# A change to a kernel

A Trainium2 kernel in raw Bass. Each change is traced through the code before it is run; then its result is given, and at the end why.

## The inputs

From the reference program:

~~~python
kernel_name = 'mk_lm_tower_d1_tok_ids512_r4_483175'
~~~

The reference program's inputs, by name, type and shape:

~~~text
x: int32 [2, 1024]
L0_tok_emb_table: float32 [125, 128]
L0_tok_conv_w: float32 [128, 4, 2]
L0_attn_Wq: float32 [512, 128]
L0_attn_Wk: float32 [512, 128]
L0_attn_Wv: float32 [512, 128]
L0_attn_Wo: float32 [128, 512]
L0_ffn_ln_g: float32 [128]
L0_ffn_ln_b: float32 [128]
L0_ffn_attn_w: float32 [128, 128]
L0_ffn_attn_b: float32 [128]
L0_ffn_gate_w: float32 [8, 128]
L0_ffn_fc1_w: float32 [8, 512, 128]
L0_ffn_fc1_b: float32 [8, 512]
L0_ffn_fc2_w: float32 [8, 128, 512]
L0_ffn_fc2_b: float32 [8, 128]
L0_ffn_next_w: float32 [128, 128]
L0_ffn_next_b: float32 [128]
~~~

## The kernel

This version passes the check below. Parts that the changes do not touch are left out, as marked.

~~~python
from contextlib import ExitStack
import concourse.bass as bass
from concourse import mybir
F32 = mybir.dt.float32
F32R = mybir.dt.float32r
I32 = mybir.dt.int32
ALU = mybir.AluOpType
ACT = mybir.ActivationFunctionType
AX = mybir.AxisListType
C = 128
B, S = 2, 1024
HEADS, D = 8, 64
PAIRS = HEADS // 2
STEPS = B * PAIRS
CHUNK = 128
NCH = B * S // CHUNK
KCH = S // CHUNK
GROUP = 4
NG = NCH // GROUP
E, HID = 8, 512
HC = HID // 128
DUOS = B * E // 2
TAPS = 2
EPS = 1e-5
SCALE = float(D) ** -0.5
BANK = 512
SLOTS = 3
UNITS = 2 * KCH
PARTS = KCH
TILES = KCH
CONV_BANK = (0, 1, 6, 7)
MAXES = [(v, qc, keys) for v in range(STEPS) for qc in range(KCH) for keys in range(2)]
AHEAD = 12
ROW_COUNT = 16 * 2 * GROUP
WARM_START = 7
IDS_BANK = (4, 5, 6, 7)
VOCAB_ROWS = 128
EARLY_EXPERTS, LATE_EXPERTS = range(4), range(4, E)
LATE_FEATURES = ("features",)
PROLOGUE = ([("k", 0), ("q", 0)] + [("max", *m) for m in MAXES[:6]] + [LATE_FEATURES]
            + [("max", *m) for m in MAXES[6:AHEAD]])
VALUES_BEHIND = {("q", 0): (0, 1), ("max", *MAXES[2]): (2, 3, 4, 5), ("max", *MAXES[5]): (6, 7),
                 ("max", *MAXES[7]): (8, 9, 10, 11), ("max", *MAXES[10]): (12, 13, 14, 15)}
EXP_TABLE_BEHIND = ("max", *MAXES[6])
FFN_ITEMS = {(STEPS - 1, 0): [("wo",)], (STEPS - 1, 3): [("nt",)], (STEPS - 1, 5): [("xa",)], (STEPS - 1, 6): [("last den", 0)]}
PREFILLED = (2, 4, 6)
UNFILLED = ((0, 2, 0), (STEPS - 1, 4, 0), (STEPS - 1, 4, 1))
def units_of(s, part):
    return [(s, 2 * (part % 4) + i, part // 4) for i in range(2)]
def beside_values(s, part):
    items = []
    if part == 0 and s + 1 < STEPS:
        items += [("k", s + 1), ("q", s + 1)]
    if part == 3 and s > 0:
        items.append(("den", s - 1))
    return items + FFN_ITEMS.get((s, part), [])
def part_items(s, part):
    maxes = [("max", *m) for m in MAXES[AHEAD + 2 * (s * PARTS + part):][:2]]
    items = maxes[:1]
    items += [("exp", *u) for u in units_of(s, part)] + maxes[1:]
    beside = beside_values(s, part)
    items += beside
    if part % 4 < 3:
        items.append(("fill", *units_of(s, part + 1)[0]))
    if s > 0 or part > 0:
        items += [("pv", *u) for u in units_of(*divmod(s * PARTS + part - 1, PARTS))]
    if part == 0 and s > 0:
        items.append(("o", s - 1, 1))
    if part == 4:
        items += [("o", s, 0)] * (s + 1 < STEPS) + [("inv", s - 1)] * (s > 0)
    if s == STEPS - 1 and part in (1, 2, 3):
        items.append(("norms", part))
    return items
def step_items(s):
    items = [item for part in range(PARTS) for item in part_items(s, part)]
    if s == STEPS - 1:
        items += [("join",)] + [("pv", *u) for u in units_of(s, PARTS - 1)] + [("hidden",), ("last den", 1)]
    return items
NO_SLOT = ("join", "hidden", "pv", "o", "inv", "norms", "fill")
def numbered(items, first):
    n = first
    for item in items:
        if item[0] in NO_SLOT:
            yield item, None
        else:
            yield item, n
            n += 1
STEP_ITEMS = [step_items(s) for s in range(STEPS)]
FIRST = [len(PROLOGUE)]
for items_of_step in STEP_ITEMS:
    FIRST.append(FIRST[-1] + len([i for i in items_of_step if i[0] not in NO_SLOT]))
ALL_ITEMS = PROLOGUE + [i for items_of_step in STEP_ITEMS for i in items_of_step if i[0] not in NO_SLOT]
FIRST_SLOT, LATE_SLOT, SUMS_SLOT = ((FIRST[-1] - 3 + i) % SLOTS for i in range(3))
def unit(s, kc, half):
    return s * UNITS + half * KCH + kc
WHOLE_SLOT = ("exp", "max", "k", "q")
FILLED = [item[1:] for n, item in enumerate(ALL_ITEMS)
          if item[0] == "exp" and item[2] in PREFILLED and item[1:] not in UNFILLED and ALL_ITEMS[n - SLOTS][0] in WHOLE_SLOT]
def filled_up_to(turn):
    return len([u for u in FILLED if 2 * u[0] + u[2] <= turn])
def tile_added(s, kc):
    return s // 2 * (KCH - 1) + (kc - 1 if kc > 1 else kc + 1)
def sums_made(s, half):
    return s // 2 * (KCH - 1) + (KCH - 3 if (s, half) == (STEPS - 1, 1) else KCH - 1)
def build(nc, x, tables, w_in, wo_in, small_in, next_b, fc_in, out):
    VOCAB = VOCAB_ROWS
    with ExitStack() as ctx:
        def sem(name):
            return ctx.enter_context(nc.semaphore(name))
        def sb(name, shape, dt=F32, scope=ctx):
            return scope.enter_context(nc.sbuf_tensor(name, shape, dt))
        slots = [ctx.enter_context(nc.psum_tensor(f"slot{i}", [128, 2 * BANK], F32)) for i in range(SLOTS)]
        acc_o = ctx.enter_context(nc.psum_tensor("acc_o", [128, 2 * BANK], F32))
        def bank(k):
            t = slots[k // 2] if k < 2 * SLOTS else acc_o
            return t[:, (k % 2) * BANK:(k % 2 + 1) * BANK]
        ident = sb("ident", [128, 128])
# ... lines 118 to 122 left out
        table_warmer = sb("table_warmer", [128, 2])
        woT = sb("woT", [128, PAIRS, C])
        small = sb("small", [128, 2 * C + 43])
        next_b_row = sb("next_b_row", [128, C])
# ... lines 127 to 139 left out
        with ExitStack() as att:
# ... lines 141 to 146 left out
            def operands(p, scope):
                return [sb(f"{name}{p}", [128, S], F32R, scope) for name in ("q_round", "q_rest", "k_round", "k_rest", "max_rows_of")]
# ... lines 149 to 154 left out
            with ExitStack() as early:
                xR = sb("xR", [C, B * S], F32R, early)
                xL = sb("xL", [C, B * S], F32R, early)
                q_round, q_rest, k_round, k_rest, max_rows_of = zip(operands(0, early), odd_operands)
                wR = sb("wR", [C, 2, PAIRS, 2 * D], F32R, early)
                wL = sb("wL", [C, 2, PAIRS, 2 * D], F32R, early)
            fc_late = sb("fc_late", [128, E - len(EARLY_EXPERTS), 2, HC, C], F32, att)
            xaT = sb("xaT", [C, B * S], F32, att)
# ... lines 163 to 174 left out
        PAD = 2 * NCH * C
        onehot = flat[:, PAD:PAD + B * (S + 1)].rearrange("p (b n) -> p b n", b=B)
        ids_rows = residual[0:NG, 0:GROUP, :].rearrange("p t c -> p (t c)")
        ids_whole, row_select = xL[0:NG, 0:BANK], xL[0:NG, BANK:BANK + NG]
        vflat = v_all[:, :, :, :].rearrange("p s k d -> p (s k d)")
# ... lines 180 to 182 left out
        def expert(e):
            return fc_early[:, e] if e in EARLY_EXPERTS else fc_late[:, e - LATE_EXPERTS[0]]
# ... lines 185 to 195 left out
        conv_filled, h0_made, residual_made = sem("conv_filled"), sem("h0_made"), sem("residual_made")
        xt_filled, x_rounded, x_rest = sem("xt_filled"), sem("x_rounded"), sem("x_rest")
        v_filled, v_sb = sem("v_filled"), sem("v_sb")
        x_stats, x_aggr, x_std, x_rstd, x_normed = (sem(n) for n in ("x_stats", "x_aggr", "x_std", "x_rstd", "x_normed"))
# ... lines 200 to 230 left out
        def release(item):
# ... lines 232 to 234 left out
            if kind in "qk":
                return split, 2 * item[1] + (1 if kind == "k" else 2)
            if kind == "max":
                return maxed, MAXES.index(item[1:]) + 1
            if kind == "features":
                return x_rest, NG
            if kind == "wo":
                return h1_made, 2
            if kind == "nt":
                return normT_made, 1
            if kind == "xa":
                return xa_made, 2
            return (inverted, STEPS + item[1]) if kind == "last den" else (den_copied, item[1] + 1)
        def head_rows(h):
            return slice(h * D, (h + 1) * D)
        last_pair = sums[STEPS % 2][0]
        duo_slots, late_slot = (slots[FIRST_SLOT], slots[SUMS_SLOT]), slots[LATE_SLOT]
        rows_dram = nc.dram_tensor("rows_scratch", [2, 2, BANK], F32, kind="Internal").ap()
        inv_dram = nc.dram_tensor("inv_scratch", [128, 2 * S // 128], F32, kind="Internal").ap()
# ... lines 254 to 256 left out
        def _(sp):
# ... lines 258 to 263 left out
            def spread(s):
                sp.wait_ge(den_copied, s + 1)
                sp.dma_start(den_flat[:, :], den_sb[0:128:32, :]).then_inc(den_spread, 16)
                sp.wait_ge(inverted, s + 1)
                sp.dma_start(inv_dram[:, :], inv_flat[:, :]).then_inc(inv_stored, 16)
                sp.wait_ge(inv_stored, s * 16 + 16)
                if s > 0:
                    sp.wait_ge(normalised, s)
                for h in range(2):
                    sp.dma_start(inv_sb[h * D:(h + 1) * D, :],
                                 inv_dram[h * 64:(h + 1) * 64, :].rearrange("(a p) n -> a (p n)", a=1)
                                 .partition_broadcast(D).rearrange("p a n -> p (a n)")).then_inc(inv_loaded, 16)
            def max_rows(v, half):
                i = 2 * v + half
                if i > 0:
                    sp.wait_ge(max_joined, GROUP + i)
                if i > 0:
                    sp.wait_ge(rows_loaded, ROW_COUNT * i)
                for c in range(GROUP):
                    qc = half * GROUP + c
                    if i == 0:
                        sp.wait_ge(max_joined, c + 1)
# ... lines 286 to 297 left out
            def load_experts(which, loaded):
                for e in which:
                    sp.dma_start(expert(e), fc_in[e]).then_inc(loaded, 16)
# ... lines 301 to 303 left out
            for s in range(STEPS):
                max_rows(s, 1)
                if s > 0:
                    spread(s - 1)
                if s + 1 < STEPS:
                    max_rows(s + 1, 0)
                if s == PAIRS:
                    sp.wait_ge(pv_done, unit(PAIRS, 0, 0))
                if s in (PAIRS, PAIRS + 1):
                    load_experts(early[s % PAIRS * 2:][:2], fc_loaded[0])
                elif s == STEPS - 2:
                    sp.wait_ge(split, 2 * STEPS)
                    load_experts(late[:2], fc_loaded[1])
            load_experts(late[2:], fc_loaded[1])
            for d in range(DUOS):
                if d < DUOS - 1:
                    sp.wait_ge(out_made, d + 1)
                else:
                    sp.wait_ge(last_out_made, 1)
                sp.dma_start(out_d[d // (DUOS // B), d % (DUOS // B)], out_sb[d % 2]).then_inc(out_stored[d % 2], 16)
            for stored in out_stored:
                sp.wait_ge(stored, 16 * DUOS // 2)
        @block.tensor
        def _(pe):
            def keep_warm(count, to):
                for _ in range(count):
                    pe.matmul(to[:, 0:128], ident[:, :], ident[:, :], start=True, stop=True)
            pe.wait_ge(consts_made, 1)
            keep_warm(WARM_START, bank(2))
            pe.wait_ge(ids_made, 1)
            for g in range(NG):
                pe.matmul(bank(IDS_BANK[g]), row_select[:, g:g + 1].broadcast_to([NG, 128]), ids_whole,
                          start=True, stop=True).then_inc(ids_spread, 1)
            pe.wait_ge(tables_loaded, 16)
            pe.matmul(bank(3)[:, 0:TAPS * C], embT, convT, start=True, stop=True).then_inc(folded_ready, 1)
            def conv(b):
                for g in range(b * NG // B, (b + 1) * NG // B):
                    pe.wait_ge(onehot_made, (g + 2) if b == 0 else NG + 1)
                    for j in range(GROUP):
                        c0 = (g * GROUP + j) * CHUNK - b * S
                        for t in range(TAPS):
                            last = pe.matmul(bank(CONV_BANK[g])[:, j * C:(j + 1) * C], onehot[:, b, c0 + t:c0 + t + CHUNK],
                                             folded[:, t * C:(t + 1) * C], start=(t == 0), stop=(t == TAPS - 1))
                    last.then_inc(conv_filled, 1)
            pe.wait_ge(folded_sb, 1)
            conv(0)
            conv(1)
            def x_to_features(g, to):
                for j in range(GROUP):
                    last = pe.transpose(to[:, j * CHUNK:(j + 1) * CHUNK], x1[:, g * GROUP + j, :], ident[:, :])
                return last
            def values(t):
                if t == 0:
                    pe.wait_ge(wv_rest, 1)
                    pe.wait_ge(h0_made, NG)
                elif t == KCH:
                    pe.wait_ge(x_rest, NG)
                if t >= 2:
                    pe.wait_ge(v_sb, t - 1)
                rows = slice(t * CHUNK, (t + 1) * CHUNK)
                for i, (xs, ws) in enumerate(((xR, wvR), (xL, wvR), (xR, wvL))):
                    last = pe.matmul(bank(6 + t % 2), xs[:, rows], ws[:, :], start=(i == 0), stop=(i == 2))
                last.then_inc(v_filled, 1)
            for g in range(NG // B):
                pe.wait_ge(x_normed, GROUP * (g + 1))
                x_to_features(g, bank(CONV_BANK[g])).then_inc(xt_filled, 1)
            def prep_item(item, slot):
                kind = item[0]
                if kind != "features":
                    v = item[1]
                    p = v % 2
                if kind in "qk":
                    w = "qk".index(kind)
                    for half in range(2):
                        if v == 0 and kind == "k":
                            pe.wait_ge(x_rest, half + 1)
                        cols = slice(v // PAIRS * S + half * BANK, v // PAIRS * S + (half + 1) * BANK)
                        for i, (ws, xs) in enumerate(((wR, xR), (wL, xR), (wR, xL))):
                            last = pe.matmul(slot[:, half * BANK:(half + 1) * BANK], ws[:, w, v % PAIRS, :], xs[:, cols],
                                             start=(i == 0), stop=(i == 2))
                elif kind == "features":
                    pe.wait_ge(x_late_normed, 1)
                    for g in range(NG // B, NG):
                        last = x_to_features(g, slot[:, g % (NG // B) * BANK:(g % (NG // B) + 1) * BANK])
                else:
                    _, _, qc, half = item
                    if qc == 0 and half == 0:
                        pe.wait_ge(rounded, 2 * v + 2)
                    for h in range(2):
                        last = pe.matmul(slot[:, h * BANK:(h + 1) * BANK],
                                         q_round[p][head_rows(h), qc * CHUNK:(qc + 1) * CHUNK],
                                         k_round[p][head_rows(h), half * BANK:(half + 1) * BANK], start=True, stop=True)
                last.then_inc(filled, 1)
            def wo_half(b, half, slot):
                for j in range(half * GROUP, (half + 1) * GROUP):
                    for r in range(PAIRS):
                        last = pe.matmul(slot[:, j * C:(j + 1) * C], attn_out[:, b * PAIRS + r, j * CHUNK:(j + 1) * CHUNK],
                                         woT[:, r, :], start=(r == 0), stop=(r == PAIRS - 1))
                return last
            def norm_transposed(b, slot):
                pe.wait_ge(n2_made, KCH * (b + 1))
                for j in range(KCH):
                    last = pe.transpose(slot[:, j * CHUNK:(j + 1) * CHUNK], normed2[:, j, :], ident[:, :])
                return last
            def xa_half(b, half, slot):
                cols = slice(half * BANK, (half + 1) * BANK)
                if half == 0:
                    pe.wait_ge(normT_made, b + 1)
                    pe.wait_ge(n1_made, KCH * (b + 1))
                pe.matmul(slot[:, cols], attn_wT, normT[:, cols], start=True, stop=False, skip_group_check=True)
                for j in range(half * GROUP, (half + 1) * GROUP):
                    last = pe.matmul(slot[:, j * CHUNK:(j + 1) * CHUNK], h1n[:, j, :], ident[:, :],
                                     start=False, stop=True, skip_group_check=True)
                return last
            def ffn_item(item, slot):
                kind = item[0]
                if kind == "wo":
                    pe.wait_ge(normalised, PAIRS)
                    pe.wait_ge(wo_loaded, 16)
                    wo_half(0, 0, slot)
                    last = wo_half(0, 1, slot)
                elif kind == "nt":
                    last = norm_transposed(0, slot)
                else:
                    pe.wait_ge(small_loaded, 32)
                    xa_half(0, 0, slot)
                    last = xa_half(0, 1, slot)
                last.then_inc(filled, 1)
            def scores(item, slot):
                _, s, kc, half = item
                p, keys, cols = s % 2, slice(kc * CHUNK, (kc + 1) * CHUNK), slice(half * BANK, (half + 1) * BANK)
                if kc == 0 and half == 0:
                    pe.wait_ge(split, 2 * s + 2)
                terms = [(k_round[p], q_round[p]), (k_round[p], q_rest[p]), (k_rest[p], q_round[p])]
                ahead = item[1:] in FILLED
                if not ahead:
                    terms.append((minus_rows, max_rows_of[p]))
                for i, (ks, qs) in enumerate(terms):
                    if i == 3 and kc == 0:
                        pe.wait_ge(rows_loaded, ROW_COUNT * (2 * s + half + 1))
                    for h in range(2):
                        stationary = ks[head_rows(h), :] if i == 3 else ks[head_rows(h), keys]
                        last = pe.matmul(slot[:, h * BANK:(h + 1) * BANK], stationary, qs[head_rows(h), cols],
                                         start=(i == 0 and not ahead), stop=(i == len(terms) - 1), skip_group_check=ahead)
                last.then_inc(filled, 1)
            def weigh_values(item):
                _, s, kc, half = item
                cols = slice(half * BANK, (half + 1) * BANK)
                pe.wait_ge(exped, unit(s, kc, half) + 1)
                if kc == 0 and s > 0:
                    pe.wait_ge(o_copied, 2 * s - 1 + half)
                for h in range(2):
                    last = pe.matmul(acc_o[head_rows(h), cols], v_all[:, s, kc, head_rows(h)],
                                     probs[unit(s, kc, half) % TILES][:, h, :], start=(kc == 0), stop=(kc == KCH - 1))
                last.then_inc(pv_done, 1)
            def denominators(s, slot):
                for half in range(2):
                    pe.wait_ge(summed[s % 2][half], sums_made(s, half))
                for half in range(2):
                    for h in range(2):
                        quad = 32 * (2 * h + half)
                        last = pe.matmul(slot[quad:quad + 32, 0:BANK], ones[:, 0:32], sums[s % 2][half][:, h, :], start=True, stop=True)
                last.then_inc(filled, 1)
            def last_denominators(half, slot):
                s = STEPS - 1
                parts = [sums[s % 2][half]]
                pe.wait_ge(summed[s % 2][half], sums_made(s, half))
                if half == 1:
                    pe.wait_ge(joined, 1)
                    parts.append(last_pair)
                for h in range(2):
                    for i, part in enumerate(parts):
                        last = pe.matmul(slot[head_rows(h), 0:BANK], ones[:, :], part[:, h, :],
                                         start=(i == 0), stop=(i == len(parts) - 1))
                last.then_inc(filled, 1)
            def hidden(d):
                if d == 0:
# ... lines 481 to 483 left out
                    pe.wait_ge(xa_made, 2)
                elif d == 1:
                    pe.wait_ge(inverted, STEPS + 1)
                elif d in (DUOS // B, DUOS // B + DUOS // B // 2):
                    pe.wait_ge(xa_made, 2 + 1 + (d > DUOS // B))
                if d >= 2:
                    pe.wait_ge(hid_made, 2 * HC * (d - 1))
                slot = duo_slots[d % 2][:, :].rearrange("p (e r n) -> p e r n", e=2, r=HC)
                for i in range(2):
                    b, e = d // (DUOS // B), d % (DUOS // B) * 2 + i
                    toks = slice(b * S + e * CHUNK, b * S + (e + 1) * CHUNK)
                    for r in range(HC):
                        last = pe.matmul(slot[:, i, r], expert(e)[:, 0, r, :], xaT[:, toks], start=True, stop=True)
                last.then_inc(hid_filled, 1)
            def second(d):
                pe.wait_ge(hid_made, 2 * HC * (d + 1))
                if d >= 2:
                    pe.wait_ge(z_biased, d - 1)
                for i in range(2):
                    e = d % (DUOS // B) * 2 + i
                    o = (d % 2) * BANK + i * CHUNK
                    for r in range(HC):
                        last = pe.matmul(acc_o[:, o:o + CHUNK], expert(e)[:, 1, r, :], hidT[d % 2][:, i, r, :],
                                         start=(r == 0), stop=(r == HC - 1))
                last.then_inc(y_filled, 1)
            def third(d):
                pe.wait_ge(y_made, d + 1)
                for i in range(2):
                    o = (d % 2) * BANK + 2 * CHUNK + i * C
                    last = pe.matmul(acc_o[:, o:o + C], yT[d % 2][:, i * CHUNK:(i + 1) * CHUNK], next_wT,
                                     start=True, stop=True)
                last.then_inc(z_filled, 1)
            for n, item in enumerate(PROLOGUE):
                if n < 2:
                    pe.wait_ge(w_rest, n + 1)
# ... lines 519 to 524 left out
            for s in range(STEPS):
                for item, n in numbered(STEP_ITEMS[s], FIRST[s]):
                    if item[0] == "pv":
                        weigh_values(item)
                    elif item[0] == "hidden":
                        hidden(0)
                    if n is None:
                        continue
                    slot = slots[n % SLOTS]
                    if item[0] == "exp" and item[1:] in FILLED:
                        pe.wait_ge(filled_in, FILLED.index(item[1:]) + 1)
                    else:
                        pe.wait_ge(*release(ALL_ITEMS[n - SLOTS]))
                    if item[0] == "exp":
                        scores(item, slot)
                    elif item[0] == "den":
                        denominators(item[1], slot)
                    elif item[0] == "last den":
                        last_denominators(item[1], slot)
                    elif item[0] in ("wo", "nt", "xa"):
                        ffn_item(item, slot)
                    else:
                        prep_item(item, slot)
            def late_wo(half):
                pe.wait_ge(last_normalised, half + 1)
                wo_half(1, half, late_slot).then_inc(wo_filled, 1)
# ... lines 551 to 571 left out
            third(DUOS - 1)
        @block.scalar
        def _(act):
            act.dma_start(tables_sb[:, :], tables).then_inc(tables_loaded, 16)
            for w in (1, 0, 2):
                act.dma_start(raw_w[:, w], w_in[:, w]).then_inc(w_loaded, 16)
            act.wait_ge(consts_made, 1)
            act.activation(table_warmer[:, 0:1], eps[:, 0:1], ACT.Sqrt)
            def relu(g):
                act.wait_ge(conv_filled, g + 1)
                act.activation(h0[:, g * GROUP:(g + 1) * GROUP, :],
                               bank(CONV_BANK[g]).rearrange("p (t c) -> p t c", c=C), ACT.Relu).then_inc(h0_made, 1)
            def x_round(g, source):
                act.copy(xR[:, g * BANK:(g + 1) * BANK], source).then_inc(x_rounded, 1)
            def x_sqrt(g):
                own = slice(g * GROUP % KCH, g * GROUP % KCH + GROUP)
                act.wait_ge(x_aggr, GROUP * (g + 1))
                act.activation(std[:, 0, own], mv[:, own, 1], ACT.Sqrt, bias=eps[:, 0:1]).then_inc(x_std, 1)
            act.wait_ge(w_loaded, 48)
            act.copy(wR[:, 1, :, :], raw_w[:, 1]).then_inc(weights_sb, 1)
            relu(0)
            act.copy(wR[:, 0, :, :], raw_w[:, 0]).then_inc(weights_sb, 1)
            relu(1)
            x_sqrt(0)
            x_sqrt(1)
            act.copy(wvR[:, :], raw_w[:, 2].rearrange("c r n -> c (r n)")).then_inc(weights_sb, 1)
            relu(2)
            relu(3)
            for g in range(NG // B):
                act.wait_ge(xt_filled, g + 1)
                x_round(g, bank(CONV_BANK[g]))
            def act_item(item, n):
                kind, slot = item[0], slots[n % SLOTS]
                if kind == "exp":
                    _, s, kc, half = item
                    u = unit(s, kc, half)
                    act.wait_ge(filled, n + 1)
                    if u >= TILES:
                        act.wait_ge(pv_done, u - TILES + 1)
                        before = (u - TILES) // UNITS
                        act.wait_ge(summed[before % 2][1 - half], tile_added(before, kc))
                    act.activation(probs[u % TILES][:, :, :].rearrange("p h n -> p (h n)"), slot[:, :],
                                   ACT.Exp, scale=SCALE).then_inc(exped, 1)
                elif kind == "features":
                    act.wait_ge(filled, n + 1)
                    for g in range(NG // B, NG):
                        x_round(g, slot[:, g % (NG // B) * BANK:(g % (NG // B) + 1) * BANK])
                elif kind in "qk":
                    act.wait_ge(filled, n + 1)
                    act.copy((q_round if kind == "q" else k_round)[item[1] % 2][:, :], slot[:, :]).then_inc(rounded, 1)
                elif kind == "den":
                    act.wait_ge(filled, n + 1)
                    if item[1] > 0:
                        act.wait_ge(den_spread, 16 * item[1])
                    act.copy(den_sb[:, :], slot[:, 0:BANK]).then_inc(den_copied, 1)
                elif kind == "nt":
                    act.wait_ge(filled, n + 1)
                    norm_t(0, slot)
                elif kind == "xa":
                    act.wait_ge(filled, n + 1)
                    for half in range(2):
                        xa_copy(0, half, slot)
            def ln_sqrt(b):
                act.wait_ge(ln_aggr, KCH * (b + 1))
                act.activation(std[:, 0, :], mv[:, :, 1], ACT.Sqrt, bias=eps[:, 0:1]).then_inc(ln_std, 1)
                act.activation(std[:, 1, :], mv[:, :, 1], ACT.Sqrt, scale=1.0 + EPS,
                               bias=eps_squared[:, 0:1]).then_inc(ln_std, 1)
            def early_norms(which, dst, done):
                for j in range(KCH):
                    act.activation(dst[:, j, :], residual[:, j, :], ACT.Identity, bias=shift[:, which, j:j + 1],
                                   scale=rstd[:, which, j:j + 1]).then_inc(done, 1)
            def norm_t(b, slot):
                if b == 0:
                    act.wait_ge(small_loaded, 32)
                act.activation(normT[:, :], slot[:, :], ACT.Identity, bias=b_col, scale=g_col).then_inc(normT_made, 1)
            def xa_copy(b, half, slot):
                act.activation(xaT[:, b * S + half * BANK:b * S + (half + 1) * BANK], slot[:, half * BANK:(half + 1) * BANK],
                               ACT.Identity, bias=attn_b_col).then_inc(xa_made, 1)
            def value_copy(t):
                b, kc = divmod(t, KCH)
                act.wait_ge(v_filled, t + 1)
                act.copy(v_all[:, b * PAIRS:(b + 1) * PAIRS, kc, :],
                         bank(6 + t % 2).rearrange("p (r d) -> p r d", r=PAIRS)).then_inc(v_sb, 1)
            def fill(unit_item):
                _, s, kc, half = unit_item
                n = ALL_ITEMS.index(("exp", s, kc, half))
                act.wait_ge(*release(ALL_ITEMS[n - SLOTS]))
                act.wait_ge(plane_loaded, 16 * (2 * s + half) + 16)
                act.activation(slots[n % SLOTS][:, :], max_planes[half][:, :], ACT.Copy, scale=-1.0).then_inc(filled_in, 1)
            def o_copy(s, half):
                cols = slice(half * BANK, (half + 1) * BANK)
                if s == 0 and half == 0:
                    act.wait_ge(residual_made, NG)
                act.wait_ge(pv_done, unit(s, KCH - 1, half) + 1)
                act.copy(attn_out[:, s, cols], acc_o[:, cols]).then_inc(o_copied, 1)
            for n, item in enumerate(PROLOGUE):
                act_item(item, n)
                if n == 1:
                    for g in range(NG // B, NG):
                        x_sqrt(g)
                elif item == EXP_TABLE_BEHIND:
                    act.activation(table_warmer[:, 1:2], eps[:, 0:1], ACT.Exp)
                for t in VALUES_BEHIND.get(item, ()):
                    value_copy(t)
            for s in range(STEPS):
                for item, n in numbered(STEP_ITEMS[s], FIRST[s]):
                    if item[0] == "fill" and item[1:] in FILLED:
                        fill(item)
                    elif item[0] == "o":
                        o_copy(item[1], item[2])
                    elif item == ("norms", 1):
                        ln_sqrt(0)
                    elif item == ("norms", 2):
                        act.wait_ge(shifted, 2)
                        early_norms(1, normed2, n2_made)
                    elif item == ("norms", 3):
                        early_norms(0, h1n, n1_made)
                    if n is not None:
                        act_item(item, n)
            def gelu_hidden(d):
                act.wait_ge(hid_filled, d + 1)
                if d >= 2:
                    act.wait_ge(y_filled, d - 1)
                slot = duo_slots[d % 2][:, :].rearrange("p (e r n) -> p e r n", e=2, r=HC)
                for i in range(2):
                    e = d % (DUOS // B) * 2 + i
                    for r in range(HC):
                        act.activation(hidT[d % 2][:, i, r, :], slot[:, i, r], ACT.Gelu,
                                       bias=fc1_b_col[:, e * HC + r:e * HC + r + 1]).then_inc(hid_made, 1)
            def gelu_z(d):
                act.wait_ge(z_biased, d + 1)
                if d >= 2:
                    act.wait_ge(out_made, d - 1)
                act.activation(z_act[d % 2], z_pre[d % 2], ACT.Gelu).then_inc(z_made, 1)
            def late_norm_t():
                act.wait_ge(nt_filled, 1)
                norm_t(1, late_slot)
            def late_xa():
                for half in range(2):
                    act.wait_ge(xa_filled, half + 1)
                    xa_copy(1, half, late_slot)
            act.wait_ge(summed[(STEPS - 1) % 2][1], tile_added(STEPS - 1, 1))
            gelu_hidden(0)
            gelu_hidden(1)
            gelu_z(0)
            ln_sqrt(1)
            gelu_hidden(2)
            late_norm_t()
            gelu_z(1)
            gelu_hidden(3)
            late_xa()
            for d in range(DUOS // B, DUOS):
                gelu_hidden(d)
                gelu_z(d - 2)
            gelu_z(DUOS - 2)
            gelu_z(DUOS - 1)
        @block.vector
        def _(dve):
            dve.wait_ge(consts_made, 1)
            dve.tensor_copy(iota_f[:, :], iota_i[:, :]).then_inc(iota_cast, 1)
            dve.memset(onehot[:, :, 0:1], 0.0).then_inc(onehot_made, 1)
            dve.wait_ge(iota_cast, 1)
            dve.tensor_copy(row_select, ident[0:NG, 0:NG])
            dve.wait_ge(ids_loaded, 16)
            dve.tensor_scalar(ids_whole, ids_rows.bitcast(I32), float(VOCAB - 1), 0.0, ALU.min, ALU.add).then_inc(ids_made, 1)
            def make_onehot(g):
                b, first = g // (NG // B), g % (NG // B) * BANK
                dve.wait_ge(ids_spread, g + 1)
                dve.tensor_scalar(onehot[:, b, 1 + first:1 + first + BANK], bank(IDS_BANK[g]), iota_f[:, 0:1], None,
                                  ALU.is_equal).then_inc(onehot_made, 1)
            make_onehot(0)
            make_onehot(1)
            dve.wait_ge(folded_ready, 1)
            dve.tensor_copy(folded[:, :], bank(3)[:, 0:TAPS * C]).then_inc(folded_sb, 1)
            make_onehot(2)
            make_onehot(3)
            def x_statistics(g):
                if g == NG // B:
                    dve.wait_ge(x_normed, KCH)
                dve.wait_ge(h0_made, g + 1)
                chunks = range(g * GROUP, (g + 1) * GROUP)
                for t in chunks:
                    dve.bn_stats(stats[:, t % KCH, :], h0[:, t, :]).then_inc(x_stats, 1)
                for t in chunks:
                    dve.wait_ge(x_stats, t + 1)
                    dve.bn_aggr(mv[:, t % KCH, :], stats[:, t % KCH, :]).then_inc(x_aggr, 1)
            def x_inverse(g):
                own = slice(g * GROUP % KCH, g * GROUP % KCH + GROUP)
                dve.wait_ge(x_std, g + 1)
                dve.reciprocal(rstd[:, 0, own], std[:, 0, own]).then_inc(x_rstd, 1)
            def x_normalise(g):
                dve.wait_ge(x_rstd, g + 1)
                for t in range(g * GROUP, (g + 1) * GROUP):
                    dve.tensor_scalar(x1[:, t, :], h0[:, t, :], mv[:, t, 0:1], rstd[:, 0, t:t + 1],
                                      ALU.subtract, ALU.mult).then_inc(x_normed, 1)
            def x_rests(g, source):
                dve.wait_ge(x_rounded, g + 1)
                dve.tensor_tensor(xL[:, g * BANK:(g + 1) * BANK], source,
                                  xR[:, g * BANK:(g + 1) * BANK].bitcast(F32), ALU.subtract).then_inc(x_rest, 1)
            def weight_rests(w):
                dve.wait_ge(weights_sb, 2 - w)
                dve.tensor_tensor(wL[:, w, :, :], raw_w[:, w],
                                  wR[:, w, :, :].bitcast(F32), ALU.subtract).then_inc(w_rest, 1)
            def dve_item(item, n):
                kind, slot = item[0], slots[n % SLOTS]
                if kind == "features":
                    for g in range(NG // B, NG):
                        x_rests(g, slot[:, g % (NG // B) * BANK:(g % (NG // B) + 1) * BANK])
                elif kind in "qk":
                    v = item[1]
                    whole, rest = (q_round, q_rest) if kind == "q" else (k_round, k_rest)
                    dve.wait_ge(rounded, 2 * v + (1 if kind == "k" else 2))
                    dve.tensor_tensor(rest[v % 2][:, :], slot[:, :], whole[v % 2][:, :].bitcast(F32),
                                      ALU.subtract).then_inc(split, 1)
                elif kind == "max":
                    _, v, qc, keys = item
                    dve.wait_ge(filled, n + 1)
                    dve.reduce_max(half_maxes[:, :, qc, keys], slot[:, :].rearrange("p (h n) -> p h n", h=2),
                                   AX.X).then_inc(maxed, 1)
                    own, turn = slice(qc - GROUP + 1, qc + 1), 2 * v + qc // GROUP
                    if turn == 0:
                        own = slice(qc, qc + 1)
                    if keys == 1 and (turn == 0 or qc % GROUP == GROUP - 1):
                        dve.wait_ge(maxed, MAXES.index(item[1:]) + 1)
                        if turn > 1:
                            dve.wait_ge(rows_loaded, ROW_COUNT * (turn - 1))
                        dve.reduce_max(maxes[:, :, own], half_maxes[:, :, own, :], AX.X).then_inc(max_joined, 1)
                elif kind == "wo":
                    dve.wait_ge(filled, n + 1)
                    for half in range(2):
                        add_and_stats(0, half, slot)
                elif kind == "last den":
                    half = item[1]
                    cols = slice(half * BANK, (half + 1) * BANK)
                    dve.wait_ge(filled, n + 1)
                    dve.reciprocal(attn_out[:, STEPS - 1, cols], slot[:, 0:BANK]).then_inc(inverted, 1)
                    dve.wait_ge(inverted, STEPS + half)
                    dve.wait_ge(pv_done, unit(STEPS - 1, KCH - 1, half) + 1)
                    dve.tensor_tensor(attn_out[:, STEPS - 1, cols], acc_o[:, cols], attn_out[:, STEPS - 1, cols],
                                      ALU.mult).then_inc(last_normalised, 1)
            def join_last_pair():
                dve.wait_ge(den_copied, STEPS - 1)
                dve.wait_ge(exped, unit(STEPS - 1, KCH - 1, 1) + 1)
                dve.tensor_tensor(last_pair[:, :, :], probs[KCH - 2][:, :, :], probs[KCH - 1][:, :, :], ALU.add).then_inc(joined, 1)
            def invert(s):
                dve.wait_ge(den_spread, s * 16 + 16)
                dve.reciprocal(inv_flat[:, :], den_flat[:, :]).then_inc(inverted, 1)
            def add_and_stats(b, half, slot):
                own = range(half * GROUP, (half + 1) * GROUP)
                chunks = slice(b * KCH + half * GROUP, b * KCH + (half + 1) * GROUP)
                if b == 0 and half == 0:
                    dve.wait_ge(residual_made, NG)
                if b == 1 and half == 0:
                    dve.wait_ge(n1_made, KCH)
                dve.tensor_tensor(residual[:, chunks, :], slot[:, half * BANK:(half + 1) * BANK]
# ... lines 827 to 833 left out
            def ln_inverse(b):
                dve.wait_ge(ln_std, 2 * (b + 1))
                dve.reciprocal(rstd[:, :, :], std[:, :, :]).then_inc(ln_rstd, 1)
                dve.wait_ge(ln_rstd, b + 1)
            def ln_shift():
                for which in range(2):
                    dve.scalar_tensor_tensor(shift[:, which, :], mv[:, :, 0], -1.0, rstd[:, which, :],
                                             ALU.mult, ALU.mult).then_inc(shifted, 1)
            def late_norms(which, dst, done):
                for j in range(KCH):
                    dve.tensor_scalar(dst[:, j, :], residual[:, KCH + j, :], mv[:, j, 0:1], rstd[:, which, j:j + 1],
                                      ALU.subtract, ALU.mult).then_inc(done, 1)
            def dve_step(s):
                for item, n in numbered(STEP_ITEMS[s], FIRST[s]):
                    if item[0] == "inv":
                        invert(item[1])
                    elif item[0] == "join":
                        join_last_pair()
                    elif item == ("norms", 1):
                        ln_inverse(0)
                        ln_shift()
                    elif n is not None:
                        dve_item(item, n)
            weight_rests(1)
            x_statistics(0)
            weight_rests(0)
            x_statistics(1)
            for g in range(NG // B):
                x_inverse(g)
                x_normalise(g)
            dve.wait_ge(weights_sb, 3)
            dve.tensor_tensor(wvL[:, :], raw_w[:, 2].rearrange("c r n -> c (r n)"), wvR[:, :].bitcast(F32), ALU.subtract).then_inc(wv_rest, 1)
            for g in range(NG // B):
                x_rests(g, bank(CONV_BANK[g]))
            for g in range(NG // B, NG):
                x_statistics(g)
            for n, item in enumerate(PROLOGUE):
                dve_item(item, n)
                if n == 1:
                    for g in range(NG // B, NG):
                        x_inverse(g)
            for s in range(STEPS):
                dve_step(s)
            def y_bias(d):
                e = d % (DUOS // B) * 2
                if d == 0:
                    dve.wait_ge(small_loaded, 32)
                dve.wait_ge(y_filled, d + 1)
                dve.tensor_tensor(yT[d % 2].rearrange("c (e n) -> c e n", e=2),
                                  acc_o[:, (d % 2) * BANK:(d % 2) * BANK + 2 * CHUNK].rearrange("c (e n) -> c e n", e=2),
                                  fc2_b_col[:, e:e + 2].unsqueeze(2).broadcast_to([C, 2, CHUNK]), ALU.add).then_inc(y_made, 1)
            def z_bias(d):
                dve.wait_ge(z_filled, d + 1)
                if d >= 2:
                    dve.wait_ge(z_made, d - 1)
                dve.tensor_tensor(z_pre[d % 2],
                                  acc_o[:, (d % 2) * BANK + 2 * CHUNK:(d % 2 + 1) * BANK].rearrange("p (e c) -> p e c", e=2),
                                  next_b_row[:, :].unsqueeze(1).broadcast_to([128, 2, C]), ALU.add).then_inc(z_biased, 1)
            def late_add_and_stats(half):
                dve.wait_ge(wo_filled, half + 1)
                add_and_stats(1, half, late_slot)
            late_add_and_stats(0)
            y_bias(0)
            z_bias(0)
# ... lines 898 to 916 left out
        def _(pool):
# ... lines 918 to 932 left out
            last.then_inc(pads_made, 1)
            late = slice(KCH, 2 * KCH)
            pool.wait_ge(x_aggr, 2 * KCH)
            pool.tensor_tensor(x1[:, late, :], h0[:, late, :], mv[:, :, 0:1].broadcast_to([128, KCH, C]),
# ... lines 937 to 944 left out
            for g in range(NG):
                own = slice(g * GROUP, (g + 1) * GROUP)
                pool.tensor_tensor(residual[:, own, :], h0[:, own, :], x1[:, own, :], ALU.add).then_inc(residual_made, 1)
            def add(s, kc, half):
                even = sums[s % 2][half]
                chain = odd_sum if kc % 2 else even
                own = summed[s % 2][half]
                pool.wait_ge(exped, unit(s, kc, half) + 1)
                if kc == 2 and s > 1:
                    pool.wait_ge(den_copied, s - 1)
                elif kc == 3 and s + half > 0:
                    before = (s, 0) if half else (s - 1, 1)
                    pool.wait_ge(summed[before[0] % 2][before[1]], sums_made(*before))
                elif kc > 3:
                    pool.wait_ge(own, tile_added(s, kc - 2))
                first = probs[kc - 2] if kc < 4 else chain
                pool.tensor_tensor(chain[:, :, :], first[:, :, :], probs[kc][:, :, :], ALU.add).then_inc(own, 1)
            def join_chains(s, half):
                even, own = sums[s % 2][half], summed[s % 2][half]
                pool.wait_ge(own, sums_made(s, half) - 1)
                pool.tensor_tensor(even[:, :, :], even[:, :, :], odd_sum[:, :, :], ALU.add).then_inc(own, 1)
            def normalise(s):
                pool.wait_ge(inv_loaded, s * 32 + 32)
                pool.tensor_tensor(attn_out[:, s, :], attn_out[:, s, :], inv_sb[:, :], ALU.mult).then_inc(normalised, 1)
            for s in range(STEPS):
                for half in range(2):
                    last_half = (s, half) == (STEPS - 1, 1)
                    for kc in range(2, KCH - 2 if last_half else KCH):
                        if half == 1 and s > 0 and kc == (4 if last_half else 6):
                            normalise(s - 1)
                        add(s, kc, half)
# ... lines 976 to 982 left out
_OUT = ((2, 1024, 128), "float32")
def laid_out(inputs):
# ... lines 985 to 991 left out
    for o in range(C):
        for t in range(TAPS):
            tables[o // 4 * 4:o // 4 * 4 + 4, VOCAB_ROWS + t * C + o] = conv_w[o, :, t]
    w_in = np.stack([vectors[n].T.reshape(C, PAIRS, 128) for n in ("attn_Wq", "attn_Wk", "attn_Wv")], axis=1)
    wo_in = vectors["attn_Wo"].reshape(C, PAIRS, 128).transpose(2, 1, 0)
    bias_rows = np.concatenate([vectors["ffn_fc1_b"].reshape(E * HC, 128), vectors["ffn_fc2_b"],
                                np.stack([vectors[n] for n in ("ffn_ln_g", "ffn_ln_b", "ffn_attn_b")])])
# ... lines 999 to 1005 left out
def kernel(**inputs):
# ... lines 1007 to 1011 left out
    for name, a in laid_out(inputs).items():
        arrays[f"in_{name}"] = a
        args.append(nc.dram_tensor(f"in_{name}", a.shape, mybir.dt.from_np(a.dtype), kind="ExternalInput").ap())
    args.append(nc.dram_tensor("out_h", _OUT[0], mybir.dt.from_np(np.dtype(_OUT[1])), kind="ExternalOutput").ap())
# ... lines 1016 to 1019 left out
~~~

## The check

Each version is built for the chip and then run in the instruction-level simulator with its race detector on. The run must end, and the outputs must be finite and agree with the reference within bounds. A version can fail by a data race, a semaphore race, a deadlock, NaN or inf, wrong values, a read of memory that it has not written, or a refusal by the build. The simulator fills memory that was never written with NaN and refuses most reads of bytes that still belong to an earlier tile.

## Change 1, to the kernel above

~~~diff
--- before.py
+++ after.py
@@ -32,8 +32,9 @@
 MAXES = [(v, qc, keys) for v in range(STEPS) for qc in range(KCH) for keys in range(2)]
 AHEAD = 12
 ROW_COUNT = 16 * 2 * GROUP
-WARM_START = 7
+WARM_START, WARM_TABLES, WARM_CONV = 4, 2, 4
 IDS_BANK = (4, 5, 6, 7)
+FEATURE_BANK = (4, 5)
 VOCAB_ROWS = 128
 EARLY_EXPERTS, LATE_EXPERTS = range(4), range(4, E)
 LATE_FEATURES = ("features",)
@@ -334,6 +335,7 @@
             for g in range(NG):
                 pe.matmul(bank(IDS_BANK[g]), row_select[:, g:g + 1].broadcast_to([NG, 128]), ids_whole,
                           start=True, stop=True).then_inc(ids_spread, 1)
+            keep_warm(WARM_TABLES, bank(2))
             pe.wait_ge(tables_loaded, 16)
             pe.matmul(bank(3)[:, 0:TAPS * C], embT, convT, start=True, stop=True).then_inc(folded_ready, 1)
             def conv(b):
@@ -345,6 +347,7 @@
                             last = pe.matmul(bank(CONV_BANK[g])[:, j * C:(j + 1) * C], onehot[:, b, c0 + t:c0 + t + CHUNK],
                                              folded[:, t * C:(t + 1) * C], start=(t == 0), stop=(t == TAPS - 1))
                     last.then_inc(conv_filled, 1)
+            keep_warm(WARM_CONV, bank(2))
             pe.wait_ge(folded_sb, 1)
             conv(0)
             conv(1)
@@ -356,8 +359,8 @@
                 if t == 0:
                     pe.wait_ge(wv_rest, 1)
                     pe.wait_ge(h0_made, NG)
-                elif t == KCH:
-                    pe.wait_ge(x_rest, NG)
+                elif t >= KCH and t % GROUP == 0:
+                    pe.wait_ge(x_rest, t // GROUP + 1)
                 if t >= 2:
                     pe.wait_ge(v_sb, t - 1)
                 rows = slice(t * CHUNK, (t + 1) * CHUNK)
@@ -366,7 +369,7 @@
                 last.then_inc(v_filled, 1)
             for g in range(NG // B):
                 pe.wait_ge(x_normed, GROUP * (g + 1))
-                x_to_features(g, bank(CONV_BANK[g])).then_inc(xt_filled, 1)
+                x_to_features(g, bank(FEATURE_BANK[g])).then_inc(xt_filled, 1)
             def prep_item(item, slot):
                 kind = item[0]
                 if kind != "features":
@@ -374,13 +377,16 @@
                     p = v % 2
                 if kind in "qk":
                     w = "qk".index(kind)
-                    for half in range(2):
-                        if v == 0 and kind == "k":
-                            pe.wait_ge(x_rest, half + 1)
-                        cols = slice(v // PAIRS * S + half * BANK, v // PAIRS * S + (half + 1) * BANK)
-                        for i, (ws, xs) in enumerate(((wR, xR), (wL, xR), (wR, xL))):
-                            last = pe.matmul(slot[:, half * BANK:(half + 1) * BANK], ws[:, w, v % PAIRS, :], xs[:, cols],
-                                             start=(i == 0), stop=(i == 2))
+                    cols = [slice(v // PAIRS * S + half * BANK, v // PAIRS * S + (half + 1) * BANK) for half in range(2)]
+                    terms = ((wR, xR), (wL, xR), (wR, xL))
+                    first = v == 0 and kind == "k"
+                    order = [(half, i) for half in range(2) for i in range(3)]
+                    for half, i in sorted(order, key=lambda at: at[1] == 2) if first else order:
+                        if first and i != 1:
+                            pe.wait_ge(x_rounded if i == 0 else x_rest, half + 1)
+                        ws, xs = terms[i]
+                        last = pe.matmul(slot[:, half * BANK:(half + 1) * BANK], ws[:, w, v % PAIRS, :], xs[:, cols[half]],
+                                         start=(i == 0), stop=(i == 2))
                 elif kind == "features":
                     pe.wait_ge(x_late_normed, 1)
                     for g in range(NG // B, NG):
@@ -599,7 +605,7 @@
             relu(3)
             for g in range(NG // B):
                 act.wait_ge(xt_filled, g + 1)
-                x_round(g, bank(CONV_BANK[g]))
+                x_round(g, bank(FEATURE_BANK[g]))
             def act_item(item, n):
                 kind, slot = item[0], slots[n % SLOTS]
                 if kind == "exp":
@@ -740,9 +746,9 @@
                 dve.tensor_scalar(onehot[:, b, 1 + first:1 + first + BANK], bank(IDS_BANK[g]), iota_f[:, 0:1], None,
                                   ALU.is_equal).then_inc(onehot_made, 1)
             make_onehot(0)
-            make_onehot(1)
             dve.wait_ge(folded_ready, 1)
             dve.tensor_copy(folded[:, :], bank(3)[:, 0:TAPS * C]).then_inc(folded_sb, 1)
+            make_onehot(1)
             make_onehot(2)
             make_onehot(3)
             def x_statistics(g):
@@ -864,7 +870,7 @@
             dve.wait_ge(weights_sb, 3)
             dve.tensor_tensor(wvL[:, :], raw_w[:, 2].rearrange("c r n -> c (r n)"), wvR[:, :].bitcast(F32), ALU.subtract).then_inc(wv_rest, 1)
             for g in range(NG // B):
-                x_rests(g, bank(CONV_BANK[g]))
+                x_rests(g, bank(FEATURE_BANK[g]))
             for g in range(NG // B, NG):
                 x_statistics(g)
             for n, item in enumerate(PROLOGUE):
~~~

### Trace

1. The hunks in diff order.
 - Constants: `WARM_START` goes from 7 to 4; `WARM_TABLES` 2, `WARM_CONV` 4 and `FEATURE_BANK = (4, 5)` are new.
 - PE: two warm matmuls into bank 2 before the `tables_loaded` wait.
 - PE: four warm matmuls into bank 2 before the `folded_sb` wait.
 - `values(t)`: the wait `x_rest >= NG` at t=8 becomes `x_rest >= t // GROUP + 1` at t=8 and t=12.
 - PE: early feature transposes go to banks 4, 5 instead of 0, 1.
 - `prep_item` for q/k: matmul order and waits of the first k item change (slot 0, `x_rounded`, `x_rest`).
 - ACT `x_round` and DVE `x_rests` read banks 4, 5.
 - DVE: `make_onehot(1)` moves behind the `folded` copy.

2. Bank map. `bank(k)` takes `slots[k // 2]`: 0,1 are slot 0; 2,3 slot 1; 4,5 slot 2; 6,7 `acc_o`. Ids use 4..7, folded uses 3, conv uses 0,1,6,7.

3. Warm matmuls. Each writes `bank(2)[:, 0:128]` from `ident`, with start and stop both true, after `consts_made`. Can they meet a reader? Before q0, bank 2 has no printed reader. The DVE copy of `folded` reads bank 3 while the four `WARM_CONV` matmuls may still run; the Trainium skill's PSUM page makes collisions a matter of bank × quadrant, and 2 is not 3. Later, q0 writes slot 1 from the same PE, whose matmuls complete in program order. The fp32 operands and SBUF sources are those of the existing warm call. Fewer starting matmuls remove no wait.

4. DVE reorder. The new order is onehot(0), wait `folded_ready`, copy folded, then onehot(1), (2), (3). `onehot_made` is 1 from the memset, then 2, 3, 4, 5. PE conv g=0 waits for 2 and reads columns 0..512, which are the memset column plus onehot(0)'s columns 1..512. g=1 waits for 3 and needs up to column 1024: onehot(1). Groups 2 and 3 wait for 5. The counts still name the same writes.
 Is there a cycle? `folded_ready` needs `tables_loaded` and the ids matmuls, which need `ids_made`, issued earlier by DVE. PE waits for no one-hot before that matmul, so no cycle.
 Does onehot(1), now later, read bank 5 while it is rewritten? PE's next writer of bank 5 is the transpose of group 1, behind conv(1)'s `onehot_made >= 5`. Meanwhile conv(0) writes banks 0 and 1 only. The reads of 6 and 7 are still ahead of conv(1).

5. Feature transposes. g=0 waits `x_normed >= 4` and writes bank 4; g=1 waits 8 and writes bank 5. Prior readers onehot(0) and onehot(1) are closed by `onehot_made >= 5`. ACT's relu(2), relu(3) read banks 6, 7, so no collision. ACT `x_round(g)` waits `xt_filled >= g+1` and reads bank 4+g; DVE `x_rests(g)` waits `x_rounded >= g+1` before reading the same bank, so the two reads are serial. While DVE reads bank 4, ACT reads bank 5: separate banks. All three sites changed together, and the late features still use their slot argument in all three engines.

6. The next writer of banks 4, 5 is the prologue item n=2, `max(0,0,0)`, in slot 2. Lines 519 to 524, with this loop's remaining waits, are left out. Does anything printed order it after the feature reads? The k0 item before it on PE ends with `x_rest >= 1` and `x_rest >= 2`, each DVE increment following its `x_rounded` wait. Hence ACT and DVE have both finished banks 4 and 5. Item n=2 also waits `rounded >= 2`.

7. k0 in slot 0 may now start earlier. `sorted(order, key=lambda at: at[1] == 2)` is stable: (0,0),(0,1),(1,0),(1,1),(0,2),(1,2). Waits: `x_rounded >= 1`; none; `x_rounded >= 2`; none; `x_rest >= 1`; `x_rest >= 2`.
 Operands: (0,0) reads wR and xR 0:512, written by x_round(0). (0,1) reads wL and the same xR. (1,0) and (1,1) read xR 512:1024. (0,2) and (1,2) read xL with its own `x_rest`. Weights: n=0 waits `w_rest >= 1`, and DVE issues `weight_rests(1)` first, which is the index "qk" gives to k; that copy itself waits for wR[:,1].
 Banks 0, 1: the former wait for the feature readers is gone, but those readers moved too. Remaining readers are relu(0) and relu(1); `x_normed >= 8` follows `h0_made >= 2` through DVE's `x_statistics(1)`. That closes the overwrite.

8. Does interleaving the two accumulations spoil a sum? Half 0 occupies bank 0 and half 1 bank 1. The PSUM page says a start clears bits over one 2 KiB bank only, so the start of (1,0) leaves bank 0's bits set, and (0,2) adds. Each bank sees start, middle, stop. `scores` for unfilled units interleaves h=0 and h=1 across banks in the same manner with the group check on, so that check accepts such a shape. The last matmul is (1,2); it alone increments `filled`, and PE order puts (0,2) before it.
 ACT then copies the whole slot after `filled`, so all three terms of both halves are present.

9. Other q/k items keep the list order: half 0 terms 0,1,2, then half 1, without waits. q0 reads all of xR and xL 0:1024, covered by k0's waits. Items with v >= 4 read columns 1024:2048 and come after the prologue, behind values(12) with `x_rest >= 4`.

10. `values`. t=8 waits `x_rest >= 3`, columns 1024:1152 of group 2; t=9..11 stay in group 2; t=12 waits 4, and 12..15 are group 3. The xR parts are implied by `x_rounded` before each `x_rest`. t=0..7 lie in groups 0, 1, complete since k0. Did the removed `x_rest >= 4` at t=8 guard a slot? The features item is n=8; its slot's next user is n=11, whose `release` is `x_rest, NG`. The printed part shows that release value; its use in the prologue sits in left-out lines that the diff does not touch. n=11 is MAXES[9], after values 8..11. The old t=8 wait could have masked a gap here, yet the loop has to guard slot reuse for every max item through `release`, and values write only banks 6, 7 with `v_sb >= t-1`.

11. xL overlap. `ids_whole` and `row_select` lie in xL columns 0:516. x_rests(0) and (1) overwrite them after DVE's onehot(3) waited `ids_spread >= 4`, so PE's reads are over. New k0 terms before `x_rest` read only xR, not xL.

12. Semaphores. `x_rounded` has ACT as its only incrementer, `x_rest` only DVE; both are strict FIFO and the counts are monotonic, so a new PE wait has one meaning. The wait on `x_rounded` forms no cycle: ACT reaches it from `xt_filled`, already issued by PE. For `x_rest >= 2`, DVE first needs `weights_sb >= 3`, which ACT makes before x_round.

13. Weighing: the riskiest new access is the max item writing slot 2 where early features now live, closed by k0's `pe.wait_ge(x_rounded if i == 0 else x_rest, half + 1)` reaching `x_rest >= 2`. Next is the early k0 write to banks 0, 1, closed by `x_normed >= 8`. No fault remains on the printed lines; the residue is the left-out prologue waits. The forecast is a pass.

Verdict before the run: it passes the check (chance of passing: 93 in 100).

### Result

The version passed the check. It also gave the right result on a Trainium2 chip.

## Why change 1 passed

A near version failed with a data race:

~~~text
PsumBankConflict: PSUM bank conflict (core 0): PE WRITE(slot0) and the earlier DVE READ(slot0) both use PSUM bank 0, partitions 0-31, and nothing orders them: the earlier instruction is DVE instruction #39 and engine PE is only synchronized with DVE instructions through #37.
Prior Instruction I-3866 : DVE TensorTensor wait:S[x_rounded]>=1 out=[dt.float32r@xL_set:[[2048, 128], [1, 512]]] in=[dt.float32@slot0_set:[[1024, 128], [1, 512]], dt.float32@xR_set:[[2048, 128], [1, 512]]] op=AluOpType.subtract  update:S[x_rest]++1
[cut]
~~~

From that version to this one:

~~~diff
--- before.py
+++ after.py
@@ -35,4 +35,5 @@
 WARM_START, WARM_TABLES, WARM_CONV = 4, 2, 4
 IDS_BANK = (4, 5, 6, 7)
+FEATURE_BANK = (4, 5)
 VOCAB_ROWS = 128
 EARLY_EXPERTS, LATE_EXPERTS = range(4), range(4, E)
@@ -369,5 +370,5 @@
             for g in range(NG // B):
                 pe.wait_ge(x_normed, GROUP * (g + 1))
-                x_to_features(g, bank(CONV_BANK[g])).then_inc(xt_filled, 1)
+                x_to_features(g, bank(FEATURE_BANK[g])).then_inc(xt_filled, 1)
             def prep_item(item, slot):
                 kind = item[0]
@@ -605,5 +606,5 @@
             for g in range(NG // B):
                 act.wait_ge(xt_filled, g + 1)
-                x_round(g, bank(CONV_BANK[g]))
+                x_round(g, bank(FEATURE_BANK[g]))
             def act_item(item, n):
                 kind, slot = item[0], slots[n % SLOTS]
@@ -870,5 +871,5 @@
             dve.tensor_tensor(wvL[:, :], raw_w[:, 2].rearrange("c r n -> c (r n)"), wvR[:, :].bitcast(F32), ALU.subtract).then_inc(wv_rest, 1)
             for g in range(NG // B):
-                x_rests(g, bank(CONV_BANK[g]))
+                x_rests(g, bank(FEATURE_BANK[g]))
             for g in range(NG // B, NG):
                 x_statistics(g)
~~~

The easiest place to break is the first `k` item. Its matmuls now start after `x_rounded >= 1`, before DVE has made the rest.

ACT `x_round(0)` and DVE `x_rests(0)` both read the transposed features, and DVE comes second, after its own wait on `x_rounded`. `x_rounded` therefore says nothing about the DVE read.

The near version kept those features in `bank(CONV_BANK[g])`, banks 0 and 1 of slot 0, which is also the slot of item n=0. The message names a PE write to slot0 against DVE I-3866. That instruction waits `x_rounded >= 1`, subtracts `xR` from slot0 columns 0 to 511 and increments `x_rest`. This is `x_rests(0)`. The PE write is likely the first `(wR, xR)` matmul of k0.

`FEATURE_BANK = (4, 5)`, used at all three sites, moves the features into slot 2. k0's early terms then share no bank with them. Slot 2 is next written by n=2, after k0 has waited `x_rest >= 2`.

The kernel before the change kept banks 0 and 1 safe with `pe.wait_ge(x_rest, half + 1)` ahead of each half. The deciding rule, one bank and quadrant touched by two engines with nothing ordering them, comes from the message; the PSUM page gives the same rule for the hardware.

The trace in hindsight. The forecast was right. Step 7 decided it: "those readers moved too", so slot 0 holds only conv results, whose readers are closed by `x_normed >= 8`. Step 6 closes the new tenant of slot 2.

Step 10 is false in "n=11 is MAXES[9]". `LATE_FEATURES` is n=8, so n=9, 10 and 11 are MAXES[6], MAXES[7] and MAXES[8]. Its conclusion stands: n=11 is in slot 2 and comes after values 8 to 11, which sit behind MAXES[7].

Steps 6 and 10 touch the left-out prologue loop; step 6 does not need it, while step 10 assumes that the loop applies `release`. The pass settles that doubt for the simulated run, and the interleaved accumulation of step 8 gave right values in the simulator and on the chip.

To carry over. When a matmul's wait is moved from the last reader of a PSUM bank to an earlier one, check that its output bank is no longer the one the later engine still reads, and who writes the new bank next.
